# A change to a kernel

A Trainium2 kernel in Tile for eight cores. Each change is traced through the code before it is run; then its result is given, and at the end why.

## The inputs

From the reference program:

~~~python
kernel_name = 'mk_perceiver_d1_seqx_r4_8b0b00'
~~~

The reference program's inputs, by name, type and shape, before any split over the cores:

~~~text
x: bfloat16 [128, 32, 256]
ctx_1024: bfloat16 [128, 257, 256]
mask_BxSxS2_ff0: bfloat16 [128, 32, 257]
L0_xattn_Wq: bfloat16 [256, 256]
L0_xattn_bq: bfloat16 [256]
L0_xattn_Wk: bfloat16 [256, 256]
L0_xattn_bk: bfloat16 [256]
L0_xattn_Wv: bfloat16 [256, 256]
L0_xattn_bv: bfloat16 [256]
L0_xattn_Wo: bfloat16 [256, 256]
L0_xattn_bo: bfloat16 [256]
L0_attn_W_in: bfloat16 [784, 256]
L0_attn_conv_w: bfloat16 [768, 4]
L0_attn_conv_b: bfloat16 [768]
L0_attn_A_param: bfloat16 [16]
L0_attn_dt_bias: bfloat16 [16]
L0_attn_W_out: bfloat16 [256, 256]
L0_ffn_w_router: bfloat16 [8, 256]
L0_ffn_w_gate: bfloat16 [8, 256, 704]
L0_ffn_w_up: bfloat16 [8, 256, 704]
L0_ffn_w_down: bfloat16 [8, 704, 256]
~~~

## The kernel

This version passes the check below. Lines that stand in the diff are not repeated here, as marked.

~~~python
from concourse import mybir
import concourse.bass as bass
BF = mybir.dt.bfloat16
F32 = mybir.dt.float32
FR = mybir.dt.float32r
AF = mybir.ActivationFunctionType
ALU = mybir.AluOpType
AX = mybir.AxisListType
CORES = ("core_a", "core_b", "hbm")
NB = 16
S = 32
T = 257
D = 256
H = 16
E = 8
INTER = 704
def input_shard_spec():
    return {
        "x": (CORES, None, None),
        "ctx_1024": (CORES, None, None),
        "mask_BxSxS2_ff0": (CORES, None, None),
    }
def kernel(tc, ins, outs):
    nc = tc.nc
    ins = {k: v[tuple(slice(None) for _ in v.shape)] for k, v in ins.items()}
    out = outs[0][:, :, :]
# ... lines 27 to 33 stand in the diff
        po = tc.alloc_tile_pool(name="po", bufs=1, space=bass.MemoryType.PSUM)
        nc.scalar.preload_act_table_set("natural_log_exp_and_others")
# ... lines 36 to 82 stand in the diff
            nc.sync.dma_start(out=wd[:, e, 0:5, :], in_=ins["L0_ffn_w_down"][e, 0:640, :].rearrange("(a p) n -> p a n", p=128))
            nc.sync.dma_start(out=wd[64:128, e, 5, :], in_=ins["L0_ffn_w_down"][e, 640:704, :])
        ones_f = su.tile([128, 512], BF, name="ones_f")
        nc.gpsimd.memset(ones_f[:], 1.0)
        ident = cp.tile([128, 128], BF, name="ident")
        nc.gpsimd.affine_select(out=ident[:], in_=ones_f[:, 0:128], pattern=[[-1, 128]], compare_op=ALU.is_equal,
                                fill=0.0, base=0, channel_multiplier=1)
        ones32 = su.tile([128, 128], F32, name="ones32")
        nc.gpsimd.memset(ones32[:], 1.0)
        ident32 = cp.tile([128, 128], F32, name="ident32")
        nc.gpsimd.affine_select(out=ident32[:], in_=ones32[:], pattern=[[-1, 128]], compare_op=ALU.is_equal,
                                fill=0.0, base=0, channel_multiplier=1)
        rep32 = cp.tile([S, 4, S], F32, name="rep32")
        nc.gpsimd.affine_select(out=rep32[:], in_=ones32[0:S, :].rearrange("p (a b) -> p a b", a=4), pattern=[[0, 4], [-1, S]],
                                compare_op=ALU.is_equal, fill=0.0, base=0, channel_multiplier=1)
        sel8 = cp.tile([128, 2, 4], F32, name="sel8")
        sel8a = su.tile([128, 2, 4], F32, name="sel8a")
        nc.gpsimd.affine_select(out=sel8a[:], in_=ones_f[:, 0:8].rearrange("p (a b) -> p a b", a=2), pattern=[[-16, 2], [-32, 4]],
                                compare_op=ALU.is_ge, fill=0.0, base=0, channel_multiplier=1)
# ... lines 102 to 108 stand in the diff
                                compare_op=ALU.is_ge, fill=0.0, base=0, channel_multiplier=1)
        nc.gpsimd.affine_select(out=btri[:], in_=btria[:], pattern=[[32, 4], [1, S]],
                                compare_op=ALU.is_ge, fill=0.0, base=0, channel_multiplier=-1)
        utri = cp.tile([S, S], F32, name="utri")
        nc.gpsimd.affine_select(out=utri[:], in_=ones_f[0:S, 0:S], pattern=[[-1, S]], compare_op=ALU.is_gt,
                                fill=0.0, base=0, channel_multiplier=1)
# ... lines 115 to 120 stand in the diff
            pt = pa.tile([128, 1024], BF, name="pt", tag="a")
            for j, s_ in enumerate(srcs):
                nc.tensor.transpose(pt[:, j * k:(j + 1) * k], s_, ident[0:k, 0:k])
            return pt[:, 0:n * k].rearrange("p (n k) -> p n k", n=n)
        def tpose_hl(hi, lo, src):
            pt = pa.tile([128, 512], F32, name="pt32", tag="a")
            for j in range(2):
                nc.tensor.transpose(pt[:, j * 128:(j + 1) * 128], src[:, j * 128:(j + 1) * 128], ident32[:])
            v = pt[:, 0:256].rearrange("p (n k) -> p n k", n=2)
            nc.scalar.copy(out=hi, in_=v)
            nc.vector.tensor_tensor(out=lo, in0=v, in1=hi, op=ALU.subtract)
        def wT(name, src, na, perm=False):
            t = cp.tile([128, 2, na * 128], BF, name=name)
            for j in range(2):
                pt = tpose(None, [src[:, a, j * 128:(j + 1) * 128] for a in range(na)])
                if perm:
                    for a in range(na):
                        nc.vector.tensor_copy(
                            out=t[:, j, a * 128:(a + 1) * 128].rearrange("p (g h d) -> p g h d", g=2, h=4),
                            in_=pt[:, a, :].rearrange("p (h g d) -> p g h d", g=2, h=4))
# ... lines 141 to 175 stand in the diff
        nc.vector.tensor_copy(out=bkf[:], in_=bk_sb[:])
        qs = ap_.tile([128, 2, 512], F32, name="qs")
        for j in range(2):
            pq = pa.tile([128, 512], F32, name="pq", tag="a")
            for n in range(4):
                nc.tensor.matmul(pq[:], lhsT=wqT[:, n % 2, j * 128:(j + 1) * 128],
# ... lines 182 to 296 stand in the diff
        y_all = cp.tile([128, 8, D], F32, name="y_all")
# ... lines 298 to 321 stand in the diff
            z = wp.tile([128, 4, H], F32, name="z", tag="z")
            nc.vector.tensor_tensor(out=z[:, 0, :], in0=pz[:, 0:16], in1=dtb_rep[:], op=ALU.add)
# ... lines 324 to 329 stand in the diff
            pc = pa.tile([128, 512], F32, name="pc", tag="a")
            btf = btri[:].rearrange("p a b -> p (a b)")
            nc.tensor.matmul(pc[:, 0:16], lhsT=btf, rhs=amat[:, i, :], start=True, stop=True)
# ... lines 333 to 343 stand in the diff
            for m in range(6):
                for n in range(4):
                    nc.tensor.matmul(px[:, m * S:(m + 1) * S], lhsT=winT[:, n % 2, m * 128:(m + 1) * 128],
                                     rhs=h2T[:, 0, n // 2, n % 2, 0:S], start=(n == 0), stop=(n == 3))
            nc.vector.tensor_copy(out=xp[:, :, 3:S + 3], in_=px[:, 0:6 * S].rearrange("p (a b) -> p a b", a=6))
            acc = sp2.tile([128, 6, S], F32, name="acc")
            tmp = sp2.tile([128, 6, S], F32, name="tmpc")
            cv = sp2.tile([128, 6, S], F32, name="cv")
            for k in range(4):
                dst = acc if k == 0 else tmp
                nc.vector.tensor_tensor(out=dst[:], in0=xp[:, :, k:k + S], in1=convw[:, :, k:k + 1].to_broadcast([128, 6, S]), op=ALU.mult)
# ... lines 355 to 365 stand in the diff
                                 start=True, stop=True)
            al = sp2.tile([S, H, S], F32, name="al")
            nc.vector.tensor_tensor(out=al[:], in0=amat[0:S, 0, :].unsqueeze(2).to_broadcast([S, H, S]),
# ... lines 369 to 392 stand in the diff
                cc.wait_inc(recv, 16, acquire=[y_all[:]])
        def chunk_tail(i):
            oy = wp.tile([128, H, 16], F32, name="oy", tag="oy")
            nc.vector.tensor_tensor(out=oy[:], in0=y_all[:, 0, :].rearrange("p (h d) -> p h d", h=H),
                                    in1=rnorm[:, i, :].unsqueeze(2).to_broadcast([128, H, 16]), op=ALU.mult)
# ... lines 398 to 438 stand in the diff
            for k in range(2):
                nc.tensor.matmul(pr_[:, 0:8], lhsT=h3T[:, k, i, :], rhs=wrT[:, k, :], start=(k == 0), stop=False)
            for k in range(2):
                nc.tensor.matmul(pr_[:, 0:8], lhsT=h3loT[:, k, :], rhs=wrT[:, k, :], start=False, stop=(k == 1))
            lg = wp.tile([128, 4, 8], F32, name="lg", tag="lg")
            nc.vector.tensor_copy(out=lg[:, 0, :], in_=pr_[:, 0:8])
            nc.vector.max(out=lg[:, 1, :], in_=lg[:, 0, :])
            sm = wp.tile([128, 4], F32, name="sm", tag="sm")
            nc.vector.tensor_scalar(out=sm[:, 0:1], in0=lg[:, 1, 0:1], scalar1=-1.0, scalar2=None, op0=ALU.mult)
            nc.scalar.activation(out=lg[:, 2, :], in_=lg[:, 0, :], func=AF.Exp, bias=sm[:, 0:1])
            nc.vector.scalar_tensor_tensor(out=lg[:, 3, :], in0=lg[:, 0, :], scalar=lg[:, 1, 1:2], in1=lg[:, 2, :],
                                           op0=ALU.is_ge, op1=ALU.mult)
            nc.vector.tensor_reduce(out=sm[:, 1:2], in_=lg[:, 3, :], axis=AX.X, op=ALU.add)
            nc.vector.reciprocal(out=sm[:, 2:3], in_=sm[:, 1:2])
            nc.vector.tensor_scalar(out=gates[:, i, :], in0=lg[:, 3, :], scalar1=sm[:, 2:3], scalar2=None, op0=ALU.mult)
        acc = []
        for i in range(2):
            acc.append(ps.tile([128, 2, 256], F32, name="yacc%d" % i))
        h3f = [h3T[:, k, :, :].rearrange("p a b -> p (a b)") for k in range(2)]
        for e in range(E):
            pgb = pa.tile([128, 512], F32, name="pgb", tag="a")
            for i in range(4):
                nc.tensor.matmul(pgb[:, i * 128:(i + 1) * 128], lhsT=gates[:, i, e:e + 1].to_broadcast([128, 128]), rhs=ident[:],
                                 start=True, stop=True)
            hg = mp.tile([128, 2, 512], BF, name="hg", tag="hg", bufs=2)
            nc.vector.tensor_tensor(out=hg[:], in0=h3T[:].rearrange("p k a b -> p k (a b)"),
                                    in1=pgb[:].unsqueeze(1).to_broadcast([128, 2, 512]), op=ALU.mult)
# ... lines 466 to 472 stand in the diff
                    nc.tensor.matmul(gu[1][:], lhsT=wu[:, e, k, c0:c0 + 128], rhs=hg[:, k, :], start=(k == 0), stop=(k == 1))
                sg = mp.tile([128, 512], BF, name="sg", tag="sg", bufs=2)
                nc.scalar.activation(out=sg[:], in_=gu[0][:], func=AF.Silu)
                nc.vector.tensor_tensor(out=ht[:, m, :], in0=gu[1][:], in1=sg[:], op=ALU.mult)
            for i in range(4):
                for m in range(6):
                    nc.tensor.matmul(acc[i // 2][:, i % 2, :], lhsT=ht[:, m, i * 128:(i + 1) * 128], rhs=wd[:, e, m, :],
                                     start=(e == 0 and m == 0 and i % 2 == 0), stop=(e == E - 1 and m == 5), skip_group_check=True)
        mine = mp.tile([128, 4, D], BF, name="mine")
        every = mp.tile([128, 8, 4 * D], BF, name="every")
        for i in range(4):
            nc.vector.tensor_tensor(out=mine[:, i, :], in0=acc[i // 2][:, i % 2, :], in1=x2[:, i, :], op=ALU.add)
        minef = mine[:].rearrange("p a b -> p (a b)")
        with tc.collective(replica_groups=[list(range(8))], shared_outs=[every[:]], sems=1) as cc:
            (recv,) = cc.sems
            cc.remote_dma_broadcast_einops(every[:], minef, remote_sem=recv, repeat="R p f -> S p R f")
            cc.wait_inc(recv, 16, acquire=[every[:]])
        of = out.flatten_outer_dims().rearrange("(r i p) d -> p r i d", r=8, p=128)
        for r in range(8):
            nc.sync.dma_start(out=of[:, r, :, :], in_=every[:, r, :].rearrange("p (i d) -> p i d", i=4))
        mp.release()
        ps.release()
~~~

## The check

Each version is built for the chip and then run in the instruction-level simulator with its race detector on. The run must end, and the outputs must be finite and agree with the reference within bounds. A version can fail by a data race, a semaphore race, a deadlock, NaN or inf, wrong values, a read of memory that it has not written, or a refusal by the build. The simulator fills memory that was never written with NaN and refuses most reads of bytes that still belong to an earlier tile. Tile gives a tile its slot at its first write; tiles of one tag take their slots in the order in which the code first writes them, while other ready work may be reordered; a deadlock over slots is found when the kernel is built. The race detector takes semaphore waits and drains, with what follows from them, as order. Queue order serves between TensorE's matmuls and transposes, except in the row-tile case below; on another engine it does not order a compute instruction's write after an earlier compute instruction's read, whatever the distance. It also counts as data races, when nothing orders them, two engines on one PSUM bank and 32-partition quadrant, reads included; two matmuls from different row tiles of one tiling mode into one bank and quadrant; and two Pool instructions in which different Q7 cores both read or both write the same 16 partitions, the cores being counted from each operand's start partition. A wait on an engine's compute instruction covers its earlier compute instructions. Most reads of SBUF or PSUM bytes last written under another tensor's name are refused, padding included.

## Change 1, to the kernel above

~~~diff
--- before.py
+++ after.py
@@ -27,7 +27,7 @@
     fast = False
     with tc.sbuf_pool(name="const", bufs=1) as cp, \
          tc.sbuf_pool(name="work", bufs=2) as wp, \
-         tc.tile_pool(name="pa", bufs=3, space=bass.MemoryType.PSUM) as pa:
+         tc.tile_pool(name="pa", bufs=4, space=bass.MemoryType.PSUM) as pa:
         ap_ = tc.alloc_tile_pool(name="att", bufs=1)
         su = tc.alloc_tile_pool(name="su", bufs=1, side="right")
         ps = tc.alloc_tile_pool(name="ps", bufs=3, space=bass.MemoryType.PSUM)
@@ -36,47 +36,65 @@
         x_sb = su.tile([128, 4, D], BF, name="x_sb")
         nc.sync.dma_start(out=x_sb[:], in_=ins["x"].flatten_outer_dims().rearrange("(i p) d -> p i d", p=128))
         wn = {}
-        for k in ("L0_xattn_Wq", "L0_xattn_Wk", "L0_xattn_Wv", "L0_xattn_Wo"):
+        def load_w(k):
             wn[k] = su.tile([128, 2, D], BF, name="n_" + k)
             nc.sync.dma_start(out=wn[k][:], in_=ins[k].rearrange("(a p) c -> p a c", p=128))
+        ctx_sb = ap_.tile([128, NB, 2, D], BF, name="ctx_sb")
+        mrep = ap_.tile([128, NB, T], BF, name="mrep")
+        def load_ctx(b):
+            nc.sync.dma_start(out=ctx_sb[:, b, :, :], in_=ins["ctx_1024"][b, 0:256, :].rearrange("(t p) c -> p t c", p=128))
+        def load_mask(c):
+            for h in range(4):
+                nc.sync.dma_start(out=mrep[32 * h:32 * h + 32, 4 * c:4 * c + 4, :],
+                                  in_=ins["mask_BxSxS2_ff0"][4 * c:4 * c + 4].rearrange("b q t -> q b t"))
+        load_w("L0_xattn_Wq")
+        load_w("L0_xattn_Wk")
+        load_ctx(0)
+        load_w("L0_xattn_Wv")
         bq_sb = cp.tile([128, 2], BF, name="bq_sb")
         bk_sb = cp.tile([128, 2], BF, name="bk_sb")
         bv_sb = cp.tile([128, 2], BF, name="bv_sb")
+        ctxl = su.tile([16, D], BF, name="ctxl")
         with nc.allow_non_contiguous_dma(reason="bias columns"):
-            nc.scalar.dma_start(out=bq_sb[:], in_=ins["L0_xattn_bq"].rearrange("(a p) -> p a", p=128))
-            nc.scalar.dma_start(out=bk_sb[:], in_=ins["L0_xattn_bk"].rearrange("(a p) -> p a", p=128))
-            nc.scalar.dma_start(out=bv_sb[:], in_=ins["L0_xattn_bv"].rearrange("(a p) -> p a", p=128))
+            nc.sync.dma_start(out=bq_sb[:], in_=ins["L0_xattn_bq"].rearrange("(a p) -> p a", p=128))
+            nc.sync.dma_start(out=bk_sb[:], in_=ins["L0_xattn_bk"].rearrange("(a p) -> p a", p=128))
+            nc.sync.dma_start(out=ctxl[:], in_=ins["ctx_1024"][:, T - 1, :])
+            load_ctx(1)
+            load_mask(0)
+            nc.sync.dma_start(out=bv_sb[:], in_=ins["L0_xattn_bv"].rearrange("(a p) -> p a", p=128))
+        load_ctx(2)
+        load_ctx(3)
+        load_w("L0_xattn_Wo")
         bo_rep = su.tile([128, D], BF, name="bo_rep")
-        nc.scalar.dma_start(out=bo_rep[:], in_=ins["L0_xattn_bo"].partition_broadcast(128))
-        mrep = ap_.tile([128, NB, T], BF, name="mrep")
-        ctxl = su.tile([16, D], BF, name="ctxl")
-        nc.sync.dma_start(out=ctxl[:], in_=ins["ctx_1024"][:, T - 1, :])
-        ctx_sb = ap_.tile([128, NB, 2, D], BF, name="ctx_sb")
-        for h in range(4):
-            nc.scalar.dma_start(out=mrep[32 * h:32 * h + 32, :, :], in_=ins["mask_BxSxS2_ff0"].rearrange("b q t -> q b t"))
-        for b in range(NB):
-            nc.sync.dma_start(out=ctx_sb[:, b, :, :], in_=ins["ctx_1024"][b, 0:256, :].rearrange("(t p) c -> p t c", p=128))
+        nc.sync.dma_start(out=bo_rep[:], in_=ins["L0_xattn_bo"].partition_broadcast(128))
+        load_ctx(4)
+        load_mask(1)
         win = su.tile([128, 6, D], BF, name="win")
         nc.sync.dma_start(out=win[:], in_=ins["L0_attn_W_in"][0:768, :].rearrange("(a p) c -> p a c", p=128))
         wdt = su.tile([16, D], BF, name="wdt")
         nc.sync.dma_start(out=wdt[:], in_=ins["L0_attn_W_in"][768:784, :])
-        wout = su.tile([128, 2, D], BF, name="wout")
-        nc.sync.dma_start(out=wout[:], in_=ins["L0_attn_W_out"].rearrange("(a p) c -> p a c", p=128))
+        for b in range(5, 8):
+            load_ctx(b)
         convw = cp.tile([128, 6, 4], BF, name="convw")
         convb = cp.tile([128, 6], BF, name="convb")
         with nc.allow_non_contiguous_dma(reason="conv columns"):
-            nc.scalar.dma_start(out=convw[:], in_=ins["L0_attn_conv_w"].rearrange("(a p) k -> p a k", p=128))
-            nc.scalar.dma_start(out=convb[:], in_=ins["L0_attn_conv_b"].rearrange("(a p) -> p a", p=128))
+            nc.sync.dma_start(out=convw[:], in_=ins["L0_attn_conv_w"].rearrange("(a p) k -> p a k", p=128))
+            nc.sync.dma_start(out=convb[:], in_=ins["L0_attn_conv_b"].rearrange("(a p) -> p a", p=128))
         ap_rep = cp.tile([128, H], BF, name="ap_rep")
         dtb_rep = cp.tile([128, H], BF, name="dtb_rep")
-        nc.scalar.dma_start(out=ap_rep[:], in_=ins["L0_attn_A_param"].partition_broadcast(128))
-        nc.scalar.dma_start(out=dtb_rep[:], in_=ins["L0_attn_dt_bias"].partition_broadcast(128))
+        nc.sync.dma_start(out=ap_rep[:], in_=ins["L0_attn_A_param"].partition_broadcast(128))
+        nc.sync.dma_start(out=dtb_rep[:], in_=ins["L0_attn_dt_bias"].partition_broadcast(128))
+        wout = su.tile([128, 2, D], BF, name="wout")
+        nc.sync.dma_start(out=wout[:], in_=ins["L0_attn_W_out"].rearrange("(a p) c -> p a c", p=128))
         wr = su.tile([8, D], BF, name="wr")
-        nc.scalar.dma_start(out=wr[:], in_=ins["L0_ffn_w_router"])
+        nc.sync.dma_start(out=wr[:], in_=ins["L0_ffn_w_router"])
+        for c in range(2, 4):
+            load_mask(c)
+            for b in range(4 * c, 4 * c + 4):
+                load_ctx(b)
         wg = cp.tile([128, E, 2, INTER], BF, name="wg")
         wu = cp.tile([128, E, 2, INTER], BF, name="wu")
         wd = cp.tile([128, E, 6, D], BF, name="wd")
-        nc.gpsimd.memset(wd[0:64, :, 5, :], 0.0)
         for e in range(E):
             nc.sync.dma_start(out=wg[:, e, :, :], in_=ins["L0_ffn_w_gate"][e].rearrange("(a p) n -> p a n", p=128))
             nc.sync.dma_start(out=wu[:, e, :, :], in_=ins["L0_ffn_w_up"][e].rearrange("(a p) n -> p a n", p=128))
@@ -102,7 +120,7 @@
         nc.gpsimd.affine_select(out=sel8[:], in_=sel8a[:], pattern=[[16, 2], [32, 4]],
                                 compare_op=ALU.is_ge, fill=0.0, base=15, channel_multiplier=-1)
         selv = su.tile([128, NB, 4, S], BF, name="selv")
-        nc.scalar.copy(out=selv[:], in_=ident[:].rearrange("p (h b) -> p b h", h=4)[:, 0:NB, :].unsqueeze(3).to_broadcast([128, NB, 4, S]))
+        nc.gpsimd.tensor_copy(out=selv[:], in_=ident[:].rearrange("p (h b) -> p b h", h=4)[:, 0:NB, :].unsqueeze(3).to_broadcast([128, NB, 4, S]))
         btri = cp.tile([128, 4, S], F32, name="btri")
         btria = su.tile([128, 4, S], F32, name="btria")
         nc.gpsimd.affine_select(out=btria[:], in_=ones_f[:, 0:128].rearrange("p (a b) -> p a b", a=4), pattern=[[-32, 4], [0, S]],
@@ -115,6 +133,7 @@
         causal = cp.tile([S, S], F32, name="causal")
         nc.gpsimd.affine_select(out=causal[:], in_=ones_f[0:S, 0:S], pattern=[[1, S]], compare_op=ALU.is_ge,
                                 fill=0.0, base=0, channel_multiplier=-1)
+        nc.gpsimd.memset(wd[0:64, :, 5, :], 0.0)
         def tpose(dst, srcs):
             n = len(srcs)
             k = srcs[0].shape[0]
@@ -141,35 +160,29 @@
                 else:
                     nc.vector.tensor_copy(out=t[:, j, :].rearrange("p (n k) -> p n k", n=na), in_=pt)
             return t
+        def ln_stats(mv, src):
+            st = wp.tile([128, 6], F32, name="st", tag="ln_st", bufs=4)
+            nc.vector.bn_stats(out=st[:], in_=src)
+            nc.vector.bn_aggr(out=mv, in_=st[:])
+        def ln_rstd(rs, mv, n):
+            nc.vector.tensor_scalar(out=rs[:, 0, :], in0=mv[:, :, 1], scalar1=1e-5, scalar2=None, op0=ALU.add)
+            nc.scalar.activation(out=rs[:, 1, :], in_=rs[:, 0, :], func=AF.Ln)
+            nc.scalar.activation(out=rs[:, 0, :], in_=rs[:, 1, :], func=AF.Exp, scale=-0.5)
+        def ln_apply(dst, src, mv, rs):
+            nc.vector.tensor_scalar(out=dst, in0=src, scalar1=mv[:, 0:1], scalar2=rs,
+                                    op0=ALU.subtract, op1=ALU.mult)
+        xmv = cp.tile([128, 4, 2], F32, name="xmv")
+        xrs = cp.tile([128, 2, 4], F32, name="xrs")
+        for i in range(4):
+            ln_stats(xmv[:, i, :], x_sb[:, i, :])
+        ln_rstd(xrs, xmv, 4)
         wqT = wT("wqT", wn["L0_xattn_Wq"], 2)
-        wkT = wT("wkT", wn["L0_xattn_Wk"], 2)
-        wvT = wT("wvT", wn["L0_xattn_Wv"], 2, perm=True)
-        woT = wT("woT", wn["L0_xattn_Wo"], 2)
-        def layernorm(dst, src):
-            st = wp.tile([128, 6], F32, name="st", tag="ln_st")
-            mv = wp.tile([128, 2], F32, name="mv", tag="ln_mv")
-            rs = wp.tile([128, 2], F32, name="rs", tag="ln_rs")
-            nc.vector.bn_stats(out=st[:], in_=src)
-            nc.vector.bn_aggr(out=mv[:], in_=st[:])
-            nc.vector.tensor_scalar(out=rs[:, 0:1], in0=mv[:, 1:2], scalar1=1e-5, scalar2=None, op0=ALU.add)
-            nc.scalar.activation(out=rs[:, 1:2], in_=rs[:, 0:1], func=AF.Ln)
-            nc.scalar.activation(out=rs[:, 0:1], in_=rs[:, 1:2], func=AF.Exp, scale=-0.5)
-            nc.vector.tensor_scalar(out=dst, in0=src, scalar1=mv[:, 0:1], scalar2=rs[:, 0:1],
-                                    op0=ALU.subtract, op1=ALU.mult)
         xhT = su.tile([128, 2, 2, 4, 128], BF, name="xhT")
         for i in range(4):
             xh = wp.tile([128, D], F32, name="xh", tag="h2")
-            layernorm(xh[:], x_sb[:, i, :])
+            ln_apply(xh[:], x_sb[:, i, :], xmv[:, i, :], xrs[:, 0, i:i + 1])
             tpose_hl(xhT[:, 0, :, i, :], xhT[:, 1, :, i, :], xh)
-        pb = pa.tile([128, 512], F32, name="pb", tag="a")
-        for j in range(2):
-            nc.tensor.matmul(pb[:, 0:256], lhsT=bv_sb[:, j:j + 1].to_broadcast([128, 128]), rhs=woT[:, j, :],
-                             start=(j == 0), stop=(j == 1))
-        bo_eff = su.tile([128, D], F32, name="bo_eff")
-        nc.vector.tensor_tensor(out=bo_eff[:], in0=pb[:, 0:256], in1=bo_rep[:], op=ALU.add)
-        xb = cp.tile([128, 4, D], F32, name="xb")
-        for i in range(4):
-            nc.gpsimd.tensor_tensor(out=xb[:, i, :], in0=x_sb[:, i, :], in1=bo_eff[:], op=ALU.add)
+        wkT = wT("wkT", wn["L0_xattn_Wk"], 2)
         bq4 = cp.tile([128, 2], F32, name="bq4")
         nc.vector.tensor_scalar(out=bq4[:], in0=bq_sb[:], scalar1=0.25, scalar2=None, op0=ALU.mult)
         bkf = cp.tile([128, 2], F32, name="bkf")
@@ -182,115 +195,143 @@
                                  rhs=xhT[:, n // 2, n % 2, :, :].rearrange("p a b -> p (a b)"), start=(n == 0), stop=(n == 3))
             nc.scalar.activation(out=qs[:, j, :], in_=pq[:], func=AF.Identity, scale=0.25, bias=bq4[:, j:j + 1])
         def build_qb(i):
-            qb = sp2.tile([128, 2, 4, 8, S], FR, name="qb", tag="qb", bufs=2)
+            qb = ap_.tile([128, 2, 4, 8, S], FR, name="qb", tag="qb", bufs=2)
             for j in range(2):
                 nc.gpsimd.tensor_tensor(out=qb[:, j], in0=qs[:, j, i * 128:(i + 1) * 128].rearrange("p (b q) -> p b q", b=4).unsqueeze(2).to_broadcast([128, 4, 8, S]),
                                         in1=sel8[:].rearrange("p a b -> p (a b)").unsqueeze(1).unsqueeze(3).to_broadcast([128, 4, 8, S]), op=ALU.mult)
             return qb
+        qbs = {0: build_qb(0)}
+        wvT = wT("wvT", wn["L0_xattn_Wv"], 2, perm=True)
         ctxlT = su.tile([128, 2, 16], BF, name="ctxlT")
         pt = tpose(None, [ctxl[:, 0:128], ctxl[:, 128:256]])
         nc.vector.tensor_copy(out=ctxlT[:], in_=pt)
-        klT = cp.tile([128, 2, 17], F32, name="klT")
+        klT = cp.tile([128, 2, 18], FR, name="klT")
         pk = pa.tile([128, 512], F32, name="pk", tag="a")
         for j in range(2):
             for k in range(2):
                 nc.tensor.matmul(pk[:, j * 16:(j + 1) * 16], lhsT=wkT[:, k, j * 128:(j + 1) * 128], rhs=ctxlT[:, k, :],
                                  start=(k == 0), stop=(k == 1))
-        nc.gpsimd.memset(klT[:], 0.0)
         nc.vector.tensor_tensor(out=klT[:, :, 0:16], in0=pk[:, 0:32].rearrange("p (a b) -> p a b", a=2),
                                 in1=bkf[:].unsqueeze(2).to_broadcast([128, 2, 16]), op=ALU.add)
-        vl4 = su.tile([128, 64], BF, name="vl4")
-        nc.gpsimd.memset(vl4[:], 0.0)
-        for h in range(4):
-            pv = pa.tile([128, 512], F32, name="pvl", tag="a")
-            for k in range(2):
-                nc.tensor.matmul(pv[32 * h:32 * h + 16, 0:64], lhsT=ctxlT[:, k, :],
-                                 rhs=wvT[:, k, :].rearrange("p (g h d) -> p h g d", g=4, h=4)[:, h, :, :],
-                                 start=(k == 0), stop=(k == 1))
-            nc.vector.tensor_copy(out=vl4[32 * h:32 * h + 16, :], in_=pv[32 * h:32 * h + 16, 0:64])
+        nc.vector.tensor_copy(out=klT[:, :, 16:18], in_=klT[:, :, 0:2])
         vlr = ap_.tile([128, NB, 64], BF, name="vlr")
-        for c in range(2):
-            pv = pa.tile([128, 512], F32, name="pvr", tag="a")
-            for b in range(8):
-                nc.tensor.matmul(pv[:, b * 64:(b + 1) * 64], lhsT=selv[:, c * 8 + b, :, :].rearrange("p a b -> p (a b)"),
-                                 rhs=vl4[:], start=True, stop=True)
-            nc.vector.tensor_copy(out=vlr[:, c * 8:(c + 1) * 8, :], in_=pv[:].rearrange("p (a b) -> p a b", a=8))
+        wl = {}
+        def late_setup():
+            yield
+            vl4 = su.tile([128, 64], BF, name="vl4")
+            nc.gpsimd.memset(vl4[:], 0.0)
+            for h in range(4):
+                pv = pa.tile([128, 512], F32, name="pvl", tag="a")
+                for k in range(2):
+                    nc.tensor.matmul(pv[32 * h:32 * h + 16, 0:64], lhsT=ctxlT[:, k, :],
+                                     rhs=wvT[:, k, :].rearrange("p (g h d) -> p h g d", g=4, h=4)[:, h, :, :],
+                                     start=(k == 0), stop=(k == 1))
+                nc.vector.tensor_copy(out=vl4[32 * h:32 * h + 16, :], in_=pv[32 * h:32 * h + 16, 0:64])
+            yield
+            for c in range(2):
+                pv = pa.tile([128, 512], F32, name="pvr", tag="a")
+                for b in range(8):
+                    nc.tensor.matmul(pv[:, b * 64:(b + 1) * 64], lhsT=selv[:, c * 8 + b, :, :].rearrange("p a b -> p (a b)"),
+                                     rhs=vl4[:], start=True, stop=True)
+                nc.vector.tensor_copy(out=vlr[:, c * 8:(c + 1) * 8, :], in_=pv[:].rearrange("p (a b) -> p a b", a=8))
+            yield
+            woT = wT("woT", wn["L0_xattn_Wo"], 2)
+            wl["woT"] = woT
+            pb = pa.tile([128, 512], F32, name="pb", tag="a")
+            for j in range(2):
+                nc.tensor.matmul(pb[:, 0:256], lhsT=bv_sb[:, j:j + 1].to_broadcast([128, 128]), rhs=woT[:, j, :],
+                                 start=(j == 0), stop=(j == 1))
+            bo_eff = su.tile([128, D], F32, name="bo_eff")
+            nc.vector.tensor_tensor(out=bo_eff[:], in0=pb[:, 0:256], in1=bo_rep[:], op=ALU.add)
+            for i in range(4):
+                nc.gpsimd.tensor_tensor(out=xb[:, i, :], in0=x_sb[:, i, :], in1=bo_eff[:], op=ALU.add)
+            yield
+            winT = cp.tile([128, 2, 768], BF, name="winT")
+            wl["winT"] = winT
+            for j in range(2):
+                pt = tpose(None, [win[:, a, j * 128:(j + 1) * 128] for a in range(6)])
+                nc.vector.tensor_copy(out=winT[:, j, :].rearrange("p (n k) -> p n k", n=6), in_=pt)
+            yield
+            wl["wdtT"] = wdtT = cp.tile([128, 2, 16], BF, name="wdtT")
+            pt = tpose(None, [wdt[:, 0:128], wdt[:, 128:256]])
+            nc.vector.tensor_copy(out=wdtT[:], in_=pt)
+            wl["wrT"] = wrT = cp.tile([128, 2, 8], BF, name="wrT")
+            pt = tpose(None, [wr[:, 0:128], wr[:, 128:256]])
+            nc.vector.tensor_copy(out=wrT[:], in_=pt)
+            wl["woutT"] = wT("woutT", wout, 2)
+            su.release()
         vbuf = []
-        for n in range(3):
+        for n in range(5):
             v = cp.tile([128, 2, 4, 65], BF, name="vbuf%d" % n)
             nc.gpsimd.memset(v[:, :, :, 64:65], 1.0)
             vbuf.append(v)
-        pl = ap_.tile([128, NB, 4], F32, name="pl")
-        def attn_kv(b):
+        st_cT, st_kT, st_ptl, st_pr, st_ch = {}, {}, {}, {}, {}
+        def ctx_t(b):
             pt = tpose(None, [ctx_sb[:, b, t, j * 128:(j + 1) * 128] for j in range(2) for t in range(2)])
             cT = wp.tile([128, 2, 256], BF, name="cT", tag="cT")
             nc.vector.tensor_copy(out=cT[:].rearrange("p j (t k) -> p (j t) k", t=2), in_=pt)
+            st_cT[b] = cT
+        def proj_k(b):
+            cT = st_cT[b]
             pk = pa.tile([128, 512], F32, name="pk2", tag="a")
             for j in range(2):
                 for k in range(2):
                     nc.tensor.matmul(pk[:, j * 256:(j + 1) * 256], lhsT=wkT[:, k, j * 128:(j + 1) * 128], rhs=cT[:, k, :],
                                      start=(k == 0), stop=(k == 1))
-            kT = wp.tile([128, 2, 258], FR, name="kT", tag="kT")
-            nc.vector.tensor_tensor(out=kT[:, :, 0:256], in0=pk[:].rearrange("p (j t) -> p j t", j=2),
+            kT = wp.tile([128, 2, 256], FR, name="kT", tag="kT")
+            nc.vector.tensor_tensor(out=kT[:], in0=pk[:].rearrange("p (j t) -> p j t", j=2),
                                     in1=bkf[:].unsqueeze(2).to_broadcast([128, 2, 256]), op=ALU.add)
-            nc.gpsimd.tensor_copy(out=kT[:, :, 256:258], in_=klT[:, :, b:b + 2])
+            st_kT[b] = kT
+        def proj_v(b):
+            cT = st_cT.pop(b)
             pv = pa.tile([128, 512], F32, name="pv2", tag="a")
             for t in range(2):
                 for k in range(2):
                     nc.tensor.matmul(pv[:, t * 256:(t + 1) * 256], lhsT=cT[:, k, t * 128:(t + 1) * 128], rhs=wvT[:, k, :],
                                      start=(k == 0), stop=(k == 1))
-            v = vbuf[b % 3]
-            nc.scalar.copy(out=v[:, :, :, 0:64], in_=pv[:].rearrange("p (t g d) -> p t g d", t=2, g=4))
-            return kT, v
-        def attn_p(b, kT, qb):
-            ptl = wp.tile([128, 2, 4, 128], BF, name="ptl", tag="ptl")
+            nc.scalar.copy(out=vbuf[b % 5][:, :, :, 0:64], in_=pv[:].rearrange("p (t g d) -> p t g d", t=2, g=4))
+        def chunk_state(i):
+            if i not in st_ch:
+                st_ch[i] = (wp.tile([128, 4, 4, T], BF, name="pr", tag="pr"),
+                            wp.tile([128, 2, 4, 2, 16], F32, name="orw", tag="orw"),
+                            wp.tile([128, 2, 4, 2], F32, name="dsum", tag="dsum"))
+            return st_ch[i]
+        def scores(b, g):
+            i, bb, j = b // 4, b % 4, g // 2
+            pr = chunk_state(i)[0]
+            kT, qb = st_kT[b], qbs[i]
+            sp = ps.tile([128, 512], F32, name="sp", tag="s")
+            qg = qb[:, j, bb, (g % 2) * 4:(g % 2) * 4 + 4, :].rearrange("p a b -> p (a b)")
+            nc.tensor.matmul(sp[:, 0:256], lhsT=qg, rhs=kT[:, j, :], start=True, stop=True)
+            nc.tensor.matmul(sp[:, 256:258], lhsT=qg, rhs=klT[:, j, b:b + 2], start=True, stop=True)
+            nm = wp.tile([128, 1], F32, name="nm", tag="nm", bufs=6)
+            sm_ = wp.tile([128, T], F32, name="sm_", tag="sm_", bufs=4)
+            nc.vector.tensor_tensor_reduce(out=sm_[:], in0=sp[:, 0:T], in1=mrep[:, b, :], scale=-1.0, scalar=3.0e38,
+                                           op0=ALU.add, op1=ALU.min, accum_out=nm[:])
+            nc.scalar.activation(out=pr[:, bb, g, :], in_=sm_[:], func=AF.Exp, bias=nm[:], scale=-1.0)
+        def probs_t(b, c):
+            pr = chunk_state(b // 4)[0]
+            if c == 0:
+                st_ptl[b] = wp.tile([128, 2, 4, 128], BF, name="ptl", tag="ptl")
+            pt = tpose(None, [pr[:, b % 4, 2 * c + n // 2, (n % 2) * 128:(n % 2) * 128 + 128] for n in range(4)])
+            nc.scalar.copy(out=st_ptl[b][:, :, 2 * c:2 * c + 2, :].rearrange("p t g k -> p g t k"),
+                           in_=pt.rearrange("p (g t) k -> p g t k", g=2))
+        def attn_pv(b):
             i, bb = b // 4, b % 4
-            nm = wp.tile([128, 4], F32, name="nm", tag="nm")
-            pr = wp.tile([128, 4, T], BF, name="pr", tag="pr")
-            for g in range(4):
-                j = g // 2
-                sp = ps.tile([128, 512], F32, name="sp", tag="s")
-                qg = qb[:, j, bb, (g % 2) * 4:(g % 2) * 4 + 4, :].rearrange("p a b -> p (a b)")
-                nc.tensor.matmul(sp[:, 0:258], lhsT=qg, rhs=kT[:, j, :], start=True, stop=True)
-                sm_ = wp.tile([128, T], F32, name="sm_", tag="sm_", bufs=3)
-                nc.vector.tensor_tensor_reduce(out=sm_[:], in0=sp[:, 0:T], in1=mrep[:, b, :], scale=-1.0, scalar=3.0e38,
-                                               op0=ALU.add, op1=ALU.min, accum_out=nm[:, g:g + 1])
-                nc.scalar.activation(out=pr[:, g, :], in_=sm_[:], func=AF.Exp, bias=nm[:, g:g + 1], scale=-1.0)
-            for c in range(2):
-                pt = tpose(None, [pr[:, 2 * c + n // 2, (n % 2) * 128:(n % 2) * 128 + 128] for n in range(4)])
-                nc.scalar.copy(out=ptl[:, :, 2 * c:2 * c + 2, :].rearrange("p t g k -> p g t k"), in_=pt.rearrange("p (g t) k -> p g t k", g=2))
-            nc.gpsimd.tensor_copy(out=pl[:, b, :], in_=pr[:, :, 256])
-            return ptl
-        def attn_pv(b, ptl, v, orw, dsum, pvl, op):
-            bb = b % 4
+            pr, orw, dsum = chunk_state(i)
+            ptl, v = st_ptl.pop(b), vbuf[b % 5]
+            op = po.tile([128, 512], F32, name="op", tag="o")
             for g in range(4):
                 for t in range(2):
-                    nc.tensor.matmul(op[:, bb % 2, g * 65:(g + 1) * 65], lhsT=ptl[:, t, g, :], rhs=v[:, t, g, :],
+                    nc.tensor.matmul(op[:, g * 65:(g + 1) * 65], lhsT=ptl[:, t, g, :], rhs=v[:, t, g, :],
                                      start=(t == 0), stop=(t == 1))
-            if bb % 2 == 0:
-                return
-            for c in range(2):
-                ov = op[:, c, 0:260].rearrange("p (j g d) -> p j g d", j=2, g=2)
-                b2 = bb - 1 + c
-                for h in range(4):
-                    hs = slice(32 * h, 32 * h + 32)
-                    nc.vector.tensor_tensor(out=orw[hs, :, b2, :, :], in0=ov[hs, :, :, h * 16:(h + 1) * 16],
-                                            in1=pvl[hs, :, b2, :, :], op=ALU.add)
-            for j in range(2):
-                nc.vector.tensor_tensor(out=dsum[:, j, bb - 1:bb + 1, :],
-                                        in0=op[:, :, 0:260].rearrange("p c (j g d) -> p j c g d", j=2, g=2)[:, j, :, :, 64],
-                                        in1=pl[:, b - 1:b + 1, 2 * j:2 * j + 2], op=ALU.add)
-        winT = cp.tile([128, 2, 768], BF, name="winT")
-        for j in range(2):
-            pt = tpose(None, [win[:, a, j * 128:(j + 1) * 128] for a in range(6)])
-            nc.vector.tensor_copy(out=winT[:, j, :].rearrange("p (n k) -> p n k", n=6), in_=pt)
-        wdtT = cp.tile([128, 2, 16], BF, name="wdtT")
-        pt = tpose(None, [wdt[:, 0:128], wdt[:, 128:256]])
-        nc.vector.tensor_copy(out=wdtT[:], in_=pt)
-        wrT = cp.tile([128, 2, 8], BF, name="wrT")
-        pt = tpose(None, [wr[:, 0:128], wr[:, 128:256]])
-        nc.vector.tensor_copy(out=wrT[:], in_=pt)
-        woutT = wT("woutT", wout, 2)
+            ov = op[:, 0:260].rearrange("p (j g d) -> p j g d", j=2, g=2)
+            for h in range(4):
+                hs = slice(32 * h, 32 * h + 32)
+                nc.vector.tensor_copy(out=orw[hs, :, bb, :, :], in_=ov[hs, :, :, h * 16:(h + 1) * 16])
+            nc.vector.tensor_tensor(out=dsum[:, :, bb, :], in0=ov[:, :, :, 64],
+                                    in1=pr[:, bb, :, 256].rearrange("p (j g) -> p j g", j=2), op=ALU.add)
+        xb = cp.tile([128, 4, D], F32, name="xb")
         x1 = xb
         x2 = xb
         rnorm = cp.tile([128, 4, H], F32, name="rnorm")
@@ -298,24 +339,40 @@
         y_mine = cp.tile([128, D], F32, name="y_mine")
         amat = cp.tile([128, 4, H], F32, name="amat")
         h2T = cp.tile([128, 4, 2, 2, 128], BF, name="h2T")
-        def chunk_end(i, orw, dsum):
+        def chunk_end(i):
+            pr, orw, dsum = st_ch[i]
+            pvl = wp.tile([128, 2, 4, 2, 16], F32, name="pvl", tag="pvlw")
+            for j in range(2):
+                nc.gpsimd.tensor_tensor(out=pvl[:, j], in0=vlr[:, 4 * i:4 * i + 4, 32 * j:32 * j + 32].rearrange("p b (g d) -> p b g d", g=2),
+                                        in1=pr[:, :, 2 * j:2 * j + 2, 256].unsqueeze(3).to_broadcast([128, 4, 2, 16]), op=ALU.mult)
             rd = wp.tile([128, 16], F32, name="rd", tag="rd")
             nc.vector.reciprocal(out=rd[:], in_=dsum[:].rearrange("p a b c -> p (a b c)"))
+            yield
             on = wp.tile([128, 16, 16], F32, name="on", tag="on")
-            nc.vector.tensor_tensor(out=on[:], in0=orw[:].rearrange("p a b c d -> p (a b c) d"),
-                                    in1=rd[:].unsqueeze(2).to_broadcast([128, 16, 16]), op=ALU.mult)
+            orf = orw[:].rearrange("p a b c d -> p (a b c) d")
+            nc.vector.tensor_tensor(out=orf, in0=orf, in1=pvl[:].rearrange("p a b c d -> p (a b c) d"), op=ALU.add)
+            nc.vector.tensor_tensor(out=on[:], in0=orf, in1=rd[:].unsqueeze(2).to_broadcast([128, 16, 16]), op=ALU.mult)
             oT = wp.tile([128, 2, 4 * S], F32, name="oT", tag="oT")
             oTh = wp.tile([128, 2, 2, 4 * S], BF, name="oTh", tag="oTh")
             nc.vector.transpose(out=oT[:].rearrange("p a b -> p (a b)"), in_=on[:].rearrange("p a b -> p (a b)"))
             nc.scalar.copy(out=oTh[:, 0], in_=oT[:])
+            yield
             nc.vector.tensor_tensor(out=oTh[:, 1], in0=oT[:], in1=oTh[:, 0], op=ALU.subtract)
+            woT = wl["woT"]
             pw = pa.tile([128, 512], F32, name="pw", tag="a")
             for n in range(4):
                 nc.tensor.matmul(pw[:, 0:256], lhsT=oTh[:, n // 2, n % 2, :], rhs=woT[:, n % 2, :], start=(n == 0), stop=(n == 3))
             nc.vector.tensor_tensor(out=x1[:, i, :], in0=pw[:, 0:256], in1=xb[:, i, :], op=ALU.add)
+            mv = wp.tile([128, 1, 2], F32, name="mv", tag="ln_mv")
+            rs = wp.tile([128, 2, 1], F32, name="rs", tag="ln_rs")
+            ln_stats(mv[:, 0, :], x1[:, i, :])
+            ln_rstd(rs, mv, 1)
+            yield
             h2 = wp.tile([128, D], F32, name="h2", tag="h2")
-            layernorm(h2[:], x1[:, i, :])
+            ln_apply(h2[:], x1[:, i, :], mv[:, 0, :], rs[:, 0, :])
             tpose_hl(h2T[:, i, 0], h2T[:, i, 1], h2)
+            yield
+            wdtT = wl["wdtT"]
             pz = pa.tile([128, 512], F32, name="pz", tag="a")
             for n in range(4):
                 nc.tensor.matmul(pz[:, 0:16], lhsT=h2T[:, i, n // 2, n % 2, :], rhs=wdtT[:, n % 2, :], start=(n == 0), stop=(n == 3))
@@ -324,6 +381,7 @@
             nc.scalar.activation(out=z[:, 1, :], in_=z[:, 0, :], func=AF.Abs)
             nc.scalar.activation(out=z[:, 2, :], in_=z[:, 1, :], func=AF.Exp, scale=-1.0)
             nc.scalar.activation(out=z[:, 3, :], in_=z[:, 2, :], func=AF.Ln, bias=1.0)
+            yield
             nc.vector.tensor_scalar(out=z[:, 0, :], in0=z[:, 0, :], scalar1=0.0, scalar2=None, op0=ALU.max)
             nc.vector.tensor_tensor(out=z[:, 0, :], in0=z[:, 0, :], in1=z[:, 3, :], op=ALU.add)
             nc.vector.tensor_tensor(out=amat[:, i, :], in0=z[:, 0, :], in1=ap_rep[:], op=ALU.mult)
@@ -333,11 +391,16 @@
             en = wp.tile([128, 2, H], F32, name="en", tag="en")
             nc.scalar.activation(out=en[:, 0, :], in_=pc[:, 0:16], func=AF.Exp, scale=-1.0)
             nc.scalar.activation(out=en[:, 1, :], in_=pc[:, 0:16], func=AF.Exp)
+            yield
             pc2 = pa.tile([128, 512], F32, name="pc2", tag="a")
             nc.tensor.matmul(pc2[:, 0:16], lhsT=btf, rhs=en[:, 0, :], start=True, stop=True)
             nc.vector.tensor_tensor(out=en[:, 1, :], in0=pc2[:, 0:16], in1=en[:, 1, :], op=ALU.mult)
             nc.vector.reciprocal(out=rnorm[:, i, :], in_=en[:, 1, :])
+            yield
         def ssm():
+            sp2 = tc.alloc_tile_pool(name="ssmp", bufs=1, side="right", reuse_waits="tile")
+            wl["sp2"] = sp2
+            winT = wl["winT"]
             xp = sp2.tile([128, 6, S + 3], F32, name="xp")
             nc.gpsimd.memset(xp[:, :, 0:3], 0.0)
             px = pa.tile([128, 512], F32, name="px", tag="a")
@@ -355,11 +418,13 @@
                 if k:
                     nc.vector.tensor_tensor(out=acc[:], in0=acc[:], in1=tmp[:], op=ALU.add)
             nc.vector.tensor_tensor(out=cv[:], in0=acc[:], in1=convb[:].unsqueeze(2).to_broadcast([128, 6, S]), op=ALU.add)
+            yield
             cb = sp2.tile([128, 2, 8, S], F32, name="cb")
             for j in range(2):
                 for m in range(8):
                     nc.vector.tensor_scalar(out=cb[:, j, m, :], in0=cv[:, j, :], scalar1=sel8[:, m % 2, m // 2:m // 2 + 1],
                                             scalar2=None, op0=ALU.mult)
+            yield
             pg = ps.tile([128, 512], F32, name="pg", tag="s")
             for j in range(2):
                 nc.tensor.matmul(pg[0:S, j * 256:(j + 1) * 256], lhsT=cv[:, 2 + j, :], rhs=cb[:, j, :, :].rearrange("p a b -> p (a b)"),
@@ -369,24 +434,30 @@
                                     in1=causal[:].unsqueeze(1).to_broadcast([S, H, S]), op=ALU.mult)
             pd = ps.tile([128, 512], F32, name="pd", tag="s")
             nc.tensor.matmul(pd[0:S, :], lhsT=utri[:], rhs=al[:].rearrange("p a b -> p (a b)"), start=True, stop=True)
+            yield
             lm = sp2.tile([S, H, S], F32, name="lm")
             nc.scalar.activation(out=lm[:].rearrange("p a b -> p (a b)"), in_=pd[0:S, :], func=AF.Exp)
             nc.vector.tensor_tensor(out=lm[:], in0=lm[:], in1=causal[:].unsqueeze(1).to_broadcast([S, H, S]), op=ALU.mult)
+            yield
             mm = sp2.tile([S, H, S], F32, name="mm")
             nc.vector.tensor_tensor(out=mm[:].rearrange("p a b -> p (a b)"), in0=pg[0:S, :], in1=lm[:].rearrange("p a b -> p (a b)"), op=ALU.mult)
+            yield
             ptx = pa.tile([128, 512], F32, name="ptx", tag="a")
             for j in range(2):
                 nc.tensor.transpose(ptx[0:S, j * 128:(j + 1) * 128], cv[:, 4 + j, :], ident32[:])
             xs = sp2.tile([S, D], F32, name="xs")
             nc.vector.tensor_copy(out=xs[:], in_=ptx[0:S, 0:D])
+            yield
             py = pa.tile([128, 512], F32, name="py", tag="a")
             for h in range(H):
                 nc.tensor.matmul(py[0:S, h * 16:(h + 1) * 16], lhsT=mm[:, h, :], rhs=xs[:, h * 16:(h + 1) * 16], start=True, stop=True)
             ysb = sp2.tile([S, D], F32, name="ysb")
             nc.vector.tensor_copy(out=ysb[:], in_=py[0:S, 0:256])
+            yield
             pyr = pa.tile([128, 512], F32, name="pyr", tag="a")
             nc.tensor.matmul(pyr[:, 0:256], lhsT=rep32[:].rearrange("p a b -> p (a b)"), rhs=ysb[:], start=True, stop=True)
             nc.vector.tensor_copy(out=y_mine[:], in_=pyr[:, 0:256])
+            yield
             with tc.collective(replica_groups=[list(range(8))], shared_outs=[y_all[:]], sems=1) as cc:
                 (recv,) = cc.sems
                 cc.remote_dma_broadcast_einops(y_all[:], y_mine[:], remote_sem=recv, repeat="R p f -> S p R f")
@@ -398,41 +469,75 @@
             oyf = oy[:].rearrange("p a b -> p (a b)")
             oyT = wp.tile([128, 2, 2, 128], BF, name="oyT", tag="oyT")
             tpose_hl(oyT[:, 0], oyT[:, 1], oyf)
+            yield
+            woutT = wl["woutT"]
             pw = pa.tile([128, 512], F32, name="pw2", tag="a")
             for n in range(4):
                 nc.tensor.matmul(pw[:, 0:256], lhsT=oyT[:, n // 2, n % 2, :], rhs=woutT[:, n % 2, :], start=(n == 0), stop=(n == 3))
             nc.vector.tensor_tensor(out=x2[:, i, :], in0=pw[:, 0:256], in1=x1[:, i, :], op=ALU.add)
-        su.release()
-        sp2 = tc.alloc_tile_pool(name="ssmp", bufs=1, side="right", reuse_waits="tile")
-        for i in range(4):
-            orw = wp.tile([128, 2, 4, 2, 16], F32, name="orw", tag="orw")
-            dsum = wp.tile([128, 2, 4, 2], F32, name="dsum", tag="dsum")
-            pvl = wp.tile([128, 2, 4, 2, 16], F32, name="pvl", tag="pvlw")
-            qb = build_qb(i)
-            for b in range(4 * i, 4 * i + 4):
-                kT, v = attn_kv(b)
-                ptl = attn_p(b, kT, qb)
-                nc.gpsimd.tensor_tensor(out=pvl[:, :, b % 4, :, :], in0=vlr[:, b, :].rearrange("p (j g d) -> p j g d", j=2, g=2),
-                                        in1=pl[:, b, :].rearrange("p (j g) -> p j g", j=2).unsqueeze(3).to_broadcast([128, 2, 2, 16]), op=ALU.mult)
-                if b % 2 == 0:
-                    op = po.tile([128, 2, 512], F32, name="op", tag="o")
-                attn_pv(b, ptl, v, orw, dsum, pvl, op)
-            chunk_end(i, orw, dsum)
+            yield
+        live = [late_setup()]
+        ssm_done = [False]
+        def run_ssm():
+            yield from ssm()
+            ssm_done[0] = True
+        def after(i):
+            yield from chunk_end(i)
             if i == 0:
-                ssm()
-        for i in range(4):
-            chunk_tail(i)
+                yield from run_ssm()
+            while not ssm_done[0]:
+                yield
+            for _ in range(2):
+                yield
+            yield from chunk_tail(i)
+        def advance():
+            for g_ in list(live):
+                if next(g_, "end") == "end":
+                    live.remove(g_)
+        for s in range(NB + 4):
+            a, b1, c2, d3, e4 = s, s - 1, s - 2, s - 3, s - 4
+            on_ = lambda n: 0 <= n < NB
+            if on_(c2) and c2 % 4 == 0 and c2 // 4 + 1 < 4:
+                qbs[c2 // 4 + 1] = build_qb(c2 // 4 + 1)
+            if on_(c2):
+                scores(c2, 0)
+                scores(c2, 1)
+            if on_(a):
+                ctx_t(a)
+            if on_(c2):
+                scores(c2, 2)
+            if on_(b1):
+                proj_k(b1)
+            if on_(d3):
+                probs_t(d3, 0)
+            if on_(c2):
+                scores(c2, 3)
+            if on_(b1):
+                proj_v(b1)
+            if on_(d3):
+                probs_t(d3, 1)
+            advance()
+            if on_(e4):
+                attn_pv(e4)
+                if e4 % 4 == 3:
+                    live.append(after(e4 // 4))
+        while live:
+            advance()
+        wrT = wl["wrT"]
         po.release()
         ps.release()
-        sp2.release()
+        wl["sp2"].release()
         ap_.release()
         ps = tc.alloc_tile_pool(name="ps2", bufs=1, space=bass.MemoryType.PSUM)
         mp = tc.alloc_tile_pool(name="moe", bufs=1)
         h3T = cp.tile([128, 2, 4, 128], BF, name="h3T")
         gates = cp.tile([128, 4, E], BF, name="gates")
         for i in range(4):
+            ln_stats(xmv[:, i, :], x2[:, i, :])
+        ln_rstd(xrs, xmv, 4)
+        for i in range(4):
             h3f32 = wp.tile([128, D], F32, name="h3f32", tag="h3f")
-            layernorm(h3f32[:], x2[:, i, :])
+            ln_apply(h3f32[:], x2[:, i, :], xmv[:, i, :], xrs[:, 0, i:i + 1])
             h3loT = wp.tile([128, 2, 128], BF, name="h3loT", tag="h3lo")
             tpose_hl(h3T[:, :, i, :], h3loT[:], h3f32)
             pr_ = pa.tile([128, 512], F32, name="pr_", tag="a")
@@ -466,7 +571,7 @@
             ht = mp.tile([128, 6, 512], BF, name="ht", tag="ht", bufs=2)
             for m in range(6):
                 c0 = m * 128 if m < 5 else INTER - 128
-                gu = [ps.tile([128, 512], F32, name="gu%d" % q_, tag="gu", bufs=3) for q_ in range(2)]
+                gu = [ps.tile([128, 512], F32, name="gu%d" % q_, tag="gu", bufs=2) for q_ in range(2)]
                 for k in range(2):
                     nc.tensor.matmul(gu[0][:], lhsT=wg[:, e, k, c0:c0 + 128], rhs=h3f[k], start=(k == 0), stop=(k == 1))
                 for k in range(2):
~~~

### Trace

1. Hunks in order, no judgement.
- `pa` goes from 3 to 4 PSUM bufs.
- Loads: all go on `nc.sync`, split by `load_ctx(b)` and `load_mask(c)`. The `wd` memset moves to after the selects.
- `selv` is now copied by GpSimd.
- `layernorm` is split into `ln_stats`, `ln_rstd`, `ln_apply`, with `xmv`, `xrs`.
- `qb` moves from `sp2` to `ap_`; `klT` becomes FR with 18 columns; `kT` has 256 columns.
- `late_setup` is a generator ending in `su.release()`.
- There are 5 `vbuf`; `pr` is per chunk, `[128, 4, 4, T]`; `op` has one bank; `pl` is gone.
- `chunk_end`, `ssm`, `chunk_tail` become generators, and `ssm` allocates `sp2`.
- A 20-trip pipeline loop is added; `gu` bufs go from 3 to 2.

2. PSUM banks. First phase: 4 (`pa`) + 3 (`ps` tag "s") + 1 (`po`, `[128, 512]` F32) = 8. Second phase: 4 + 2 (`yacc0`, `yacc1`) + 2 (`gu`) = 8. Both fill PSUM exactly. The two `gu` tiles of one `m` are consumed by the Silu and the multiply before the next `m` needs them.

3. SBUF, with 32-byte padding.
- `cp`: weights 69632; masks and identities 2080; small loads 256; `xmv`, `xrs`, `bq4`, `bkf` 128; `klT` 160; five transposed weights 5120; `winT`, `wdtT`, `wrT` 3168; `vbuf` 5280; `xb` 4096; `rnorm`, `y_all`, `y_mine`, `amat`, `h2T` 13824; `h3T`, `gates` 2112. Sum 105856.
- `wp`: `pr` 16448, `kT` 4096, `ptl` 4096, `sm_` 4224, the rest 23296. Sum 52160.
- `ap_`: 16384 + 8224 + 4096 + 2048 + 16384 (`qb`) = 47136.
- `su`: 23776. `sp2` later is about 13400, which is smaller.
Total 228928. The backed partition is 229376 bytes, so 448 remain. The Trainium skill's SBUF page gives about 208 KiB (212992) after a reserve for the SWDGE descriptor ring, and the sum exceeds that by 15936. No `gpsimd.dma_start` stands in the printed lines, but whether the builder still holds the reserve, or gives every late `cp` tile its own bytes throughout, is not shown. This stays open as the main refusal risk.

4. Do `su` tiles outlive `su.release()`? `advance()` runs once per `s`. The generator's nexts are: s=0 nothing, s=1 `vl4`, s=2 `vlr`, s=3 `woT` and `xb`, s=4 `winT`, s=5 the remaining transposes and the release. Later code reads only `wl[...]`, `vlr` and `xb`, none in `su`. `ssm` first runs at round 15, so `sp2` comes after the release. `xb` is assigned before the loop starts the generator. Closed by `su.release()` standing last.

5. Work tiles across trips, stage offsets a=s to e4=s-4.
- `cT(b)` is written at s=b and read at s=b+1 after `ctx_t(b+1)`: two live, two slots.
- `kT(b)` is written at s=b+1 and last read by `scores(b, 3)` at s=b+2, after `proj_k(b+1)`: two slots.
- `ptl(b)` is written at s=b+3 and read at s=b+4 after `probs_t(b+1, ...)`: two.
- `vbuf[b % 5]` is written at s=b+1 and read at s=b+4; the next write is at s=b+6. Column 64 keeps its 1.0, since the copy covers 0:64.
- `pr` of chunk 0 is last read at round 8 by the `pvl` multiply; chunk 2's is first written at s=10.
- `qb` 2 is built at s=6; `qb` 0 was last read at s=5.
The last trip, s=19, runs `attn_pv(15)` and appends `after(3)`. Every stage fits.

6. Score columns. b=0 reads `klT` 0:2, b=7 reads 7:9, b=15 reads 15:17. Columns 0:16 come from the bias add and 16:18 from the copy of 0:2, both VectorE writes under the FR name. The second matmul's `start=True` clears the bank's bits, not the data, as the Trainium skill's PSUM page says, so columns 0:256 stand. The reader takes 0:257, all written. The skill does not give an alignment rule for float32r beyond the 4-byte element, which odd b meets.

7. `pg` stays live from round 17 to 19 in tag "s". Could it starve `scores`? `ssm` yields at rounds 15 to 22. The last `scores(15, ...)` run at s=17, before that trip's `advance()`. `pg` and `pd` meet no later `sp` tile.

8. Tails. `chunk_end` has 7 yields: chunk 0 rounds 8-14, chunk 1 12-18, chunk 2 16-22, chunk 3 20-26. The ssm ends in round 23, and `after(0)` is first in `live`, so chunks 0, 1 and 2 all leave the wait then. After two yields each, all three run the first half of `chunk_tail` in round 25. Three `oyT` tiles are therefore written before any `pw2` matmul, with two slots. Does this lock up? The third `oyT` write waits while its `pt32` holds one `pa` slot. Chunk 3's `pc` needs another briefly. `pw2` of chunk 0 can still take a slot of the four, needs nothing from the third `oyT`, and frees the first. Waiting work does not bar ready work from being scheduled. It costs time only.

9. `chunk_end` operands. `pvl[:, j]` is `[128, 4, 2, 16]`, matching `vlr[:, 4*i:4*i+4, 32*j:32*j+32]` split by g and the broadcast of `pr[:, :, 2*j:2*j+2, 256]`. All are SBUF, so legal for GpSimd. `attn_pv` copies each 32-partition band into `orw`, and `pvl` is added later, giving the same sum as before. `dsum` has one PSUM input and one SBUF input, both starting at partition 0.

10. Pool core rule. The moved `wd[0:64]` memset, the `selv` copy, `pvl` and `qb` all start at partition 0, so core k always serves the same 16 partitions. The memset and the DMAs into `wd[64:128, e, 5, :]` and `wd[:, e, 0:5, :]` share no bytes.

11. Loads. `load_mask` covers c = 0; 1; 2, 3 and `load_ctx` covers 0, 1, 2, 3, 4, 5-7, 8-15: all 16 batches once. `bv_sb`, `bo_rep`, `wout` and `wr` are loaded before their readers in code, and Tile derives the waits.

12. Collective. `y_all` is acquired by `cc.wait_inc(recv, 16, acquire=[y_all[:]])` in round 23, and the first read is in round 25. The semaphore pattern is unchanged.

13. Layer norm. `mv[:, :, 1]` and `rs[:, 0, :]` are `[128, 4]` for `xmv`, `xrs` and `[128, 1]` in a chunk. In the final use `ln_stats(xmv...)` runs for all i before `ln_rstd`, and every `x2` is complete once `while live` ends.

14. Weighing. No race, unwritten read or slot cycle follows from the printed lines. The riskiest new access is the third `oyT` of round 25, closed by the independent `pw2` matmuls. The remaining doubt is the space sum, which fits the backed 224 KiB by 448 bytes but not the reduced budget; if the builder keeps the reserve, the build would refuse first. The forecast is a pass, with that refusal as the clear alternative.

Verdict before the run: it passes the check (chance of passing: 63 in 100).

### Result

The version was refused by the build.

~~~text
ValueError: Not enough space for pool "su" with 23.21875 kb per partition, max_allocated=0 in MemoryType.SB. There was 7.5 kb per partition left
Pool allocated at kernel.py:39
~~~

## Trying a fix

Step 3 left this open and found its size: its 23776 bytes for `su` are the message's 23.21875 kb. Beside `cp`, `wp` and `ap_` only 7.5 kb (7680) remain, so 16096 bytes are missing. Batch-sized `qb` tiles free 12288; MoE-only tiles moved to `mp` free 5184.

~~~diff
--- before.py
+++ after.py
@@ -195,9 +195,8 @@
                                  rhs=xhT[:, n // 2, n % 2, :, :].rearrange("p a b -> p (a b)"), start=(n == 0), stop=(n == 3))
             nc.scalar.activation(out=qs[:, j, :], in_=pq[:], func=AF.Identity, scale=0.25, bias=bq4[:, j:j + 1])
-        def build_qb(i):
-            qb = ap_.tile([128, 2, 4, 8, S], FR, name="qb", tag="qb", bufs=2)
-            for j in range(2):
-                nc.gpsimd.tensor_tensor(out=qb[:, j], in0=qs[:, j, i * 128:(i + 1) * 128].rearrange("p (b q) -> p b q", b=4).unsqueeze(2).to_broadcast([128, 4, 8, S]),
-                                        in1=sel8[:].rearrange("p a b -> p (a b)").unsqueeze(1).unsqueeze(3).to_broadcast([128, 4, 8, S]), op=ALU.mult)
+        def build_qb(b):
+            qb = ap_.tile([128, 2, 8, S], FR, name="qb", tag="qb", bufs=2)
+            nc.gpsimd.tensor_tensor(out=qb[:], in0=qs[:, :, b * S:(b + 1) * S].unsqueeze(2).to_broadcast([128, 2, 8, S]),
+                                    in1=sel8[:].rearrange("p a b -> p (a b)").unsqueeze(1).unsqueeze(3).to_broadcast([128, 2, 8, S]), op=ALU.mult)
             return qb
         qbs = {0: build_qb(0)}
@@ -300,7 +299,7 @@
             i, bb, j = b // 4, b % 4, g // 2
             pr = chunk_state(i)[0]
-            kT, qb = st_kT[b], qbs[i]
+            kT, qb = st_kT[b], qbs[b]
             sp = ps.tile([128, 512], F32, name="sp", tag="s")
-            qg = qb[:, j, bb, (g % 2) * 4:(g % 2) * 4 + 4, :].rearrange("p a b -> p (a b)")
+            qg = qb[:, j, (g % 2) * 4:(g % 2) * 4 + 4, :].rearrange("p a b -> p (a b)")
             nc.tensor.matmul(sp[:, 0:256], lhsT=qg, rhs=kT[:, j, :], start=True, stop=True)
             nc.tensor.matmul(sp[:, 256:258], lhsT=qg, rhs=klT[:, j, b:b + 2], start=True, stop=True)
@@ -498,6 +497,6 @@
             a, b1, c2, d3, e4 = s, s - 1, s - 2, s - 3, s - 4
             on_ = lambda n: 0 <= n < NB
-            if on_(c2) and c2 % 4 == 0 and c2 // 4 + 1 < 4:
-                qbs[c2 // 4 + 1] = build_qb(c2 // 4 + 1)
+            if on_(c2) and c2 + 1 < NB:
+                qbs[c2 + 1] = build_qb(c2 + 1)
             if on_(c2):
                 scores(c2, 0)
@@ -531,13 +530,13 @@
         ps = tc.alloc_tile_pool(name="ps2", bufs=1, space=bass.MemoryType.PSUM)
         mp = tc.alloc_tile_pool(name="moe", bufs=1)
-        h3T = cp.tile([128, 2, 4, 128], BF, name="h3T")
-        gates = cp.tile([128, 4, E], BF, name="gates")
+        h3T = mp.tile([128, 2, 4, 128], BF, name="h3T")
+        gates = mp.tile([128, 4, E], BF, name="gates")
         for i in range(4):
             ln_stats(xmv[:, i, :], x2[:, i, :])
         ln_rstd(xrs, xmv, 4)
         for i in range(4):
-            h3f32 = wp.tile([128, D], F32, name="h3f32", tag="h3f")
+            h3f32 = mp.tile([128, D], F32, name="h3f32", tag="h3f", bufs=2)
             ln_apply(h3f32[:], x2[:, i, :], xmv[:, i, :], xrs[:, 0, i:i + 1])
-            h3loT = wp.tile([128, 2, 128], BF, name="h3loT", tag="h3lo")
+            h3loT = mp.tile([128, 2, 128], BF, name="h3loT", tag="h3lo", bufs=2)
             tpose_hl(h3T[:, :, i, :], h3loT[:], h3f32)
             pr_ = pa.tile([128, 512], F32, name="pr_", tag="a")
~~~

The patch frees 17472 bytes against the missing 16096, leaving 1376. Two `qb` slots suffice: batch b+1 is built in the trip that scores batch b, and batch b-1 was last read one trip earlier. `mp` is allocated after `ap_` and `sp2` are released, so its growth to about 42048 bytes has room. The remaining risk is a second fault that the refusal hid, in the pipeline's slots or the `klT` matmul; a pass is more likely. Chance of passing: 73 in 100.

The patched version passed the check.

The pass confirms that the pools fit and that two batch-sized `qb` slots serve; the patched version was not run on a chip. The patch cures the fault for the check by real savings. It gives up part of the lead: `qb` is built one batch ahead instead of a chunk, with sixteen Pool multiplies for eight. The 1376 bytes left are arithmetic only, and neither group of savings was tested alone. The chunk-wide `pr` is another place to save.

## Why change 1 failed

The rule that decides the case is that all pools alive together must fit in the usable bytes of a partition. The Trainium skill's SBUF page puts these at about 208 KiB on trn2, since 16 KiB of the 224 go to the descriptor scratch. Before the change, `qb` lay in `sp2`, which was allocated after `su.release()` and could reuse that space, and `pr` held one batch, 4160 bytes in two slots instead of 16448.

On a chip. The build refuses this version, so no program exists and nothing reaches a chip.

The trace in hindsight. Step 3 had the decisive numbers in hand: the exact size of `su` and an excess of 15936 over 212992, within 160 bytes of the real shortage. It then left the matter open with "whether the builder still holds the reserve" and measured the sum against 229376. The 7680 bytes that the message leaves beside the 205152 of `cp`, `wp` and `ap_` come to 212832, which bears out the limit of about 208 KiB and not 229376. The absence of a `gpsimd.dma_start` in the printed lines was no ground for the larger limit.

Step 14 repeated that limit and forecast a pass, although the excess was far beyond any rounding in the sum. The 160-byte difference is not located; it does not affect the verdict.

The PSUM count and the slot counts for `cT`, `kT`, `ptl` and `vbuf` recount correctly. The three early `oyT` tiles of step 8 named no fault: the patched version keeps that schedule and passes.

To carry over. When a change enlarges a tile, adds tiles or slots, or moves a tile out of a pool that reused released space, add up all pools alive together and compare the sum with 208 KiB per partition on trn2, not 224.
